# Layer norm, linear-state SGD recurrence and top-6 mixture-of-experts gating

A Trainium2 kernel in Tile, and a series of changes to it. Each change is traced through the code, then its result is given.

The kernel walks 64 tiles, each holding 16 time steps of 8 batch rows on 128 partitions, and for each tile runs eight expert pairs on the tensor engine. Layer norm, Gram products, gates and a block-triangular solve are prepared ahead of use, in groups of 1, 1, 2 and then 4 tiles; `errors_1`, `errors_2` and `update` carry the recurrent state, which accumulates in the PSUM tile `wt_ps` and is copied out as `wt_hi` and `wt_lo`. Operands are split into high and low F32R halves so that the matmuls keep precision. The table `events` places each piece of work in a (tile, pair) slot, numbered 8 times the tile plus the pair. The tensor and sync queues keep that program order, while the other engines are ordered by recorded data dependencies and by the tile slots of each tag.

## The reference

~~~python
import numpy as np
import jax
import jax.numpy as jnp
def _softmax(x, axis=-1):
    return jax.nn.softmax(x, axis=axis)
def _gelu(x):
    return jax.nn.gelu(x, approximate=True)
def _silu(x):
    return jax.nn.silu(x)
def _sigmoid(x):
    return jax.nn.sigmoid(x)
def _layernorm(x, axis=-1, eps=1e-05):
    m = jnp.mean(x, axis=axis, keepdims=True)
    v = jnp.var(x, axis=axis, keepdims=True)
    return (x - m) / jnp.sqrt(v + eps)
def _scatter_add(tgt, idx, src, axis=0):
    return tgt.at[idx].add(src)
def _segment_sum(src, seg, n):
    return jax.ops.segment_sum(src, seg, n)
kernel_name = 'mk_recurrent_d1_jaxref_r4_e6d03b'
def setup_inputs(seed: int=0):
    np.random.seed(seed)
    _w = jnp.asarray
    def _L0_attn_setup():
        import jax, jax.numpy as jnp
        import numpy as np
        B, S, D = (8, 512, 256)
        key = jax.random.key(seed)
        k1, k2, k3, k4 = jax.random.split(key, 4)
        x = jax.random.normal(k1, (B, S, D), dtype=jnp.float32)
        W0 = jax.random.normal(k2, (D, D), dtype=jnp.float32) / jnp.sqrt(jnp.float32(D))
        Wkv = jax.random.normal(k3, (2 * D, D), dtype=jnp.float32) / jnp.sqrt(jnp.float32(D))
        bkv = jax.random.normal(k4, (2 * D,), dtype=jnp.float32) * 0.01
        eta = jnp.float32(0.1)
        return {'x': x, 'W0': W0, 'Wkv': Wkv, 'bkv': bkv, 'eta': eta}
    _L0_attn_in = _L0_attn_setup()
    def _L0_ffn_setup():
        import jax, jax.numpy as jnp
        import numpy as np
        HIDDEN = 256
        NUM_EXPERTS = 16
        TOP_K = 6
        EPS = 1e-10
        key = jax.random.key(seed)
        k1, k2, k3, k4 = jax.random.split(key, 4)
        tokens = jax.random.normal(k1, (4, 512, HIDDEN), dtype=jnp.float32)
        bound = 1.0 / np.sqrt(HIDDEN)
        router_w = jax.random.uniform(k2, (NUM_EXPERTS, HIDDEN), jnp.float32, -bound, bound)
        router_b = jax.random.uniform(k3, (NUM_EXPERTS,), jnp.float32, -bound, bound)
        expert_w = jax.random.normal(k4, (NUM_EXPERTS, HIDDEN, HIDDEN), dtype=jnp.float32) / np.sqrt(HIDDEN)
        return {'tokens': tokens, 'router_w': router_w, 'router_b': router_b, 'expert_w': expert_w}
    _L0_ffn_in = _L0_ffn_setup()
    _d = {'L0_attn_x': _L0_attn_in['x'], 'L0_attn_W0': _L0_attn_in['W0'], 'L0_attn_Wkv': _L0_attn_in['Wkv'], 'L0_attn_bkv': _L0_attn_in['bkv'], 'L0_attn_eta': _L0_attn_in['eta'], 'L0_ffn_router_w': _L0_ffn_in['router_w'], 'L0_ffn_router_b': _L0_ffn_in['router_b'], 'L0_ffn_expert_w': _L0_ffn_in['expert_w']}
    _x0 = _d['L0_attn_x']
    _d['L0_attn_x'] = jax.random.normal(jax.random.fold_in(jax.random.key(seed), 1), (8, 1024, 256), dtype=_x0.dtype)
    del _x0
    return _d
def reference(L0_attn_x, L0_attn_W0, L0_attn_Wkv, L0_attn_bkv, L0_attn_eta, L0_ffn_router_w, L0_ffn_router_b, L0_ffn_expert_w):
    def _L0_attn_ref(x, W0, Wkv, bkv, eta):
        import jax, jax.numpy as jnp
        import numpy as np
        B, S, D = (8, 512, 256)
        b, s, d = x.shape
        v = jnp.einsum('bsd,ed->bse', x, Wkv[d:, :]) + bkv[d:]
        scale = 2.0 / (b * d)
        def step(W, inp):
            xt, vt = inp
            y = xt @ W.T
            err = y - vt
            gW = scale * (err.T @ xt)
            return (W - eta * gW, y)
        xs = jnp.swapaxes(x, 0, 1)
        vs = jnp.swapaxes(v, 0, 1)
        _, ys = jax.lax.scan(step, W0, (xs, vs))
        return jnp.swapaxes(ys, 0, 1)
    def _L0_ffn_ref(tokens, router_w, router_b, expert_w):
        import jax, jax.numpy as jnp
        import numpy as np
        HIDDEN = 256
        NUM_EXPERTS = 16
        TOP_K = 6
        EPS = 1e-10
        B, S, H = tokens.shape
        E = expert_w.shape[0]
        T = B * S
        logits = jnp.einsum('bsh,eh->bse', tokens, router_w) + router_b
        probs = jax.nn.softmax(logits, axis=-1)
        top_p, top_i = jax.lax.top_k(probs, TOP_K)
        top_p = top_p / (jnp.sum(top_p, axis=-1, keepdims=True) + EPS)
        x = tokens.reshape(T, H)
        flat_i = top_i.reshape(T, TOP_K)
        flat_p = top_p.reshape(T, TOP_K)
        gate = jnp.zeros((T, E), dtype=flat_p.dtype)
        gate = gate.at[jnp.arange(T)[:, None], flat_i].add(flat_p)
        acc = jnp.maximum(jnp.sum(gate, axis=-1), EPS)
        out = jnp.zeros_like(x)
        for e in range(E):
            out = out + x @ expert_w[e] * gate[:, e:e + 1]
        out = (out / acc[:, None]).reshape(B, S, H)
        out = out + EPS * jnp.sum(top_p, axis=-1, keepdims=True)
        return out
    x = L0_attn_x
    xn = _layernorm(x, axis=-1)
    s = _L0_attn_ref(xn, L0_attn_W0, L0_attn_Wkv, L0_attn_bkv, L0_attn_eta)
    g = _silu(_L0_ffn_ref(xn, L0_ffn_router_w, L0_ffn_router_b, L0_ffn_expert_w))
    x = x + s * g
    return x
_drawn_inputs = setup_inputs
def setup_inputs(seed=0):
    import zlib
    import numpy as np
    out = dict(_drawn_inputs(seed))
    spreads = {}
    factors = {'L0_attn_bkv': 200.0}
    for name, (base, spread) in spreads.items():
        noise = np.random.default_rng([zlib.crc32(name.encode()), seed]).standard_normal(out[name].shape)
        drawn = base * np.exp(spread * noise) if base else spread * noise
        out[name] = jnp.asarray(drawn.astype(out[name].dtype))
    for name, factor in factors.items():
        out[name] = (out[name] * factor).astype(out[name].dtype)
    return out
~~~

## The kernel

This version passes the check below.

~~~python
from contextlib import ExitStack
import concourse.bass as bass
import concourse.tile as tile
from concourse import mybir
from concourse.masks import make_identity
from concourse._compat import with_exitstack
F32 = mybir.dt.float32
F32R = mybir.dt.float32r
AF = mybir.ActivationFunctionType
ALU = mybir.AluOpType
AX = mybir.AxisListType
PSUM = bass.MemoryType.PSUM
P = 128
Q = 32
TOP_K = 6
LN_EPS = 1e-5
EPS = 1e-10
ABSENT = -3.0e38
TAKEN = 3.0e38
GROUP = 4
AHEAD = 5
BY_PE = 4
ON_ACT = (1, 3, 5, 7, 9, 11)
@with_exitstack
def ttt_moe_kernel(
    ctx: ExitStack,
    tc: tile.TileContext,
    x: bass.AP,
    w0: bass.AP,
    wkv: bass.AP,
    bkv: bass.AP,
    eta: bass.AP,
    router_w: bass.AP,
    router_b: bass.AP,
    expert_w: bass.AP,
    out: bass.AP,
):
    nc = tc.nc
    B, S, D = x.shape
    NE = router_w.shape[0]
    KD = D // P
    TS = P // B
    NT = S // TS
    NPAIR = NE // 2
    NVR = D + NE
    NQ = P // Q
    assert D == 2 * P and TS * B == P and NT * TS == S and B == 8 and TS == 16
    const = ctx.enter_context(tc.tile_pool(name="const", bufs=1))
    state = ctx.enter_context(tc.tile_pool(name="state", bufs=2))
    xin = ctx.enter_context(tc.tile_pool(name="xin", bufs=10))
    prep = ctx.enter_context(tc.tile_pool(name="prep", bufs=AHEAD + 1))
    group = ctx.enter_context(tc.tile_pool(name="group", bufs=2))
    work = ctx.enter_context(tc.tile_pool(name="work", bufs=2))
    small = ctx.enter_context(tc.tile_pool(name="small", bufs=4))
    dram = ctx.enter_context(tc.tile_pool(name="dram", bufs=3, space=bass.MemoryType.DRAM))
    ps_misc = ctx.enter_context(tc.tile_pool(name="ps_misc", bufs=2, space=PSUM))
    ps_solve = ctx.enter_context(tc.tile_pool(name="ps_solve", bufs=1, space=PSUM))
    ps_exp = ctx.enter_context(tc.tile_pool(name="ps_exp", bufs=3, space=PSUM))
    ps_rec = ctx.enter_context(tc.tile_pool(name="ps_rec", bufs=1, space=PSUM))
    counts = [1, 1, 2]
    while sum(counts) < NT:
        counts.append(min(GROUP, NT - sum(counts)))
    where = []
    for n, c in enumerate(counts):
        where += [(n, sum(counts[:n]), j) for j in range(c)]
    x_tiles = {}
    def load(i):
        if i % 2 == 0:
            x_tiles[i // 2] = xin.tile([P, KD, D], F32, tag="in", name=f"x_{i // 2}")
        nc.sync.dma_start(
            out=x_tiles[i // 2][:, i % 2, :],
            in_=x[:, i * TS : (i + 1) * TS, :].rearrange("b t d -> t b d"),
        )
    def x_tile(i):
        return x_tiles[i // 2][:, i % 2, :]
    def solving(name):
        return ps_solve.tile([P, 512], F32, tag="solve", name=name)
    def misc(name):
        return ps_misc.tile([P, 512], F32, tag="misc", name=name)
    raws = {}
    def fetch_expert(e):
        raws[e] = xin.tile([P, KD, D], F32, tag="in", name=f"raw_{e}")
        nc.sync.dma_start(out=raws[e], in_=expert_w[e].rearrange("(k p) f -> p k f", p=P))
    load(0)
    r_raw = const.tile([NE, D], F32)
    nc.sync.dma_start(out=r_raw, in_=router_w)
    w_raw = const.tile([P, 2 * KD, D], F32)
    nc.sync.dma_start(out=w_raw[:, KD:, :], in_=wkv[D:, :].rearrange("(c p) d -> p c d", p=P))
    fetch_expert(0)
    fetch_expert(1)
    bias = const.tile([P, NVR], F32)
    nc.sync.dma_start(out=bias[:, D:], in_=router_b.partition_broadcast(P))
    eta_sb = const.tile([P, 1], F32)
    nc.sync.dma_start(out=eta_sb, in_=eta.partition_broadcast(P))
    fetch_expert(2)
    fetch_expert(3)
    nc.sync.dma_start(out=bias[:, :D], in_=bkv[D:].partition_broadcast(P))
    ident = const.tile([P, P], F32)
    make_identity(nc, ident)
    neg_half = const.tile([P, 1], F32)
    nc.gpsimd.memset(neg_half, -0.5)
    def split(hi, lo, src, engine=None):
        nc.scalar.copy(hi, src)
        (engine or nc.vector).tensor_sub(lo, src, hi.bitcast(F32))
    w_vr = [const.tile([P, KD, NVR], F32R, tag=f"w_vr{n}", name=f"w_vr{n}") for n in range(2)]
    def transpose_w():
        for k in range(KD):
            t = misc(f"wtr_{k}")
            for c in range(KD):
                nc.tensor.transpose(
                    t[:, c * P : (c + 1) * P], w_raw[:, KD + c, k * P : (k + 1) * P], ident
                )
            nc.tensor.transpose(t[:, D : D + NE], r_raw[:, k * P : (k + 1) * P], ident[:NE, :NE])
            split(w_vr[0][:, k, :], w_vr[1][:, k, :], t[:, :NVR])
    wt_ps = ps_rec.tile([P, KD * D], F32, tag="wt_ps", name="wt_ps")
    def new_state(i):
        hi = state.tile([P, KD, D], F32R, tag="wt_hi", name=f"wt_hi_{i}")
        lo = state.tile([P, KD, D], F32R, tag="wt_lo", name=f"wt_lo_{i}")
        split(hi.rearrange("p k e -> p (k e)"), lo.rearrange("p k e -> p (k e)"), wt_ps)
        return hi, lo
    def first_state():
        for n in range(2 * KD):
            k, c = n // KD, n % KD
            nc.tensor.matmul(
                wt_ps[:, k * D + c * P : k * D + (c + 1) * P],
                lhsT=w_raw[:, c, k * P : (k + 1) * P], rhs=ident,
                start=(n == 0), stop=True, skip_group_check=True,
            )
        return new_state(0)
    we = [const.tile([P, KD, NE, D], F32R, tag=f"we{n}", name=f"we{n}") for n in range(2)]
    def split_experts(pair):
        for e in (2 * pair, 2 * pair + 1):
            split(we[0][:, :, e, :], we[1][:, :, e, :], raws.pop(e), nc.gpsimd if e % 2 else nc.vector)
    def at(b, size=Q):
        return slice(b * size, (b + 1) * size)
    class Prepared:
        pass
    tiles = {}
    def layernorm(i):
        q = tiles[i] = Prepared()
        xt = x_tile(i)
        st = small.tile([P, nc.vector.BN_STATS_DIM], F32, tag="st", name=f"st_{i}")
        nc.vector.bn_stats(st, xt)
        mv = small.tile([P, nc.vector.BN_AGGR_DIM], F32, tag="mv", name=f"mv_{i}")
        nc.vector.bn_aggr(mv, st)
        ve = small.tile([P, 1], F32, tag="ve", name=f"ve_{i}")
        nc.gpsimd.tensor_scalar_add(ve, mv[:, 1:2], LN_EPS)
        rstd = small.tile([P, 1], F32, tag="rstd", name=f"rstd_{i}")
        nc.gpsimd.tensor_tensor(rstd, ve, neg_half, ALU.pow)
        q.xn = work.tile([P, D], F32, tag="xn", name=f"xn_{i}", bufs=3)
        nc.vector.tensor_scalar(q.xn, xt, mv[:, 0:1], rstd, ALU.subtract, ALU.mult)
        if i < BY_PE:
            return
        q.xT = work.tile([P, KD * P], F32, tag="xT", name=f"xT_{i}", bufs=3)
        xr = work.tile([P, D], F32, tag="xr", name=f"xr_{i}")
        nc.vector.transpose(
            xr.rearrange("p (c k t) -> p k c t", c=NQ, k=KD),
            q.xn.rearrange("p (k c t) -> p k c t", c=NQ, k=KD),
        )
        bounce = dram.tile([NQ, Q, NQ, KD * Q], F32, tag="bounce", name=f"bounce_{i}")
        nc.sync.dma_start(out=bounce.rearrange("b d c f -> (b d) (c f)"), in_=xr)
        for c in range(NQ):
            nc.sync.dma_start(
                out=q.xT[at(c), :].rearrange("p (b f) -> p b f", b=NQ),
                in_=bounce[:, :, c, :].rearrange("b d f -> d b f"),
            )
    def transpose_x(i):
        q = tiles[i]
        q.xT_two = prep.tile([P, KD, 2, P], F32R, tag="xT_two", name=f"xT_two_{i}")
        q.xT_hi, q.xT_lo = q.xT_two[:, :, 0, :], q.xT_two[:, :, 1, :]
        if i < BY_PE:
            t = misc(f"xtr_{i}")
            for k in range(KD):
                nc.tensor.transpose(t[:, k * P : (k + 1) * P], q.xn[:, k * P : (k + 1) * P], ident)
            split(q.xT_hi, q.xT_lo, t[:, : KD * P].rearrange("p (k t) -> p k t", k=KD))
        else:
            hi, lo = (a.rearrange("p k (b t) -> p k b t", b=NQ) for a in (q.xT_hi, q.xT_lo))
            split(hi, lo, q.xT.rearrange("p (b k t) -> p k b t", b=NQ, k=KD))
        q.xn_hi = prep.tile([P, D], F32R, tag="xn_hi", name=f"xn_hi_{i}")
        q.xn_lo = prep.tile([P, D], F32R, tag="xn_lo", name=f"xn_lo_{i}")
        split(q.xn_hi, q.xn_lo, q.xn, nc.gpsimd)
    def accumulate(o, hi, lo, rhs_hi, rhs_lo, first=True, **kw):
        terms = [t for a, b, r in zip(hi, lo, rhs_hi) for t in ((a, r), (b, r))]
        terms += zip(hi, rhs_lo)
        for m, (a, b) in enumerate(terms):
            nc.tensor.matmul(
                o, lhsT=a, rhs=b, start=first and m == 0, stop=(m == len(terms) - 1), **kw
            )
    def project(i, g, j):
        q = tiles[i]
        gram = misc(f"gram_{i}")
        for k in range(KD):
            nc.tensor.matmul(
                gram[:, : 2 * P], lhsT=q.xT_hi[:, k, :],
                rhs=q.xT_two[:, k, :, :].rearrange("p n t -> p (n t)"),
                start=(k == 0), stop=(k == KD - 1), skip_group_check=True,
            )
        q.gram, q.cross = gram, work.tile([P, P], F32R, tag="cross", name=f"cross_{i}")
        nc.scalar.copy(q.cross, gram[:, P : 2 * P])
        vr = misc(f"vr_{i}")
        accumulate(
            vr[:, :NVR],
            [q.xT_hi[:, k, :] for k in range(KD)], [q.xT_lo[:, k, :] for k in range(KD)],
            [w_vr[0][:, k, :] for k in range(KD)], [w_vr[1][:, k, :] for k in range(KD)],
        )
        nc.vector.tensor_add(g.lg[:, j, :NE], vr[:, D:NVR], bias[:, D:])
        q.vr = vr
    def project_end(i, g, j):
        q = tiles[i]
        nc.tensor.matmul(
            q.gram[:, :P], lhsT=q.cross, rhs=ident_r, start=False, stop=True, skip_group_check=True
        )
        q.hv = prep.tile([P, D], F32, tag="hv", name=f"hv_{i}")
        nc.vector.scalar_tensor_tensor(
            q.hv, q.vr[:, :D], -0.5, half_b, op0=ALU.mult, op1=ALU.subtract
        )
        xx = work.tile([P, P], F32, tag="xx", name=f"xx_{i}")
        nc.vector.tensor_add(xx, q.gram[:, :P], q.cross.bitcast(F32))
        nc.vector.tensor_mul(g.a[:, j, :, :], xx.unsqueeze(1).broadcast_to([P, 2, P]), masks)
    layernorm(0)
    transpose_w()
    ident_r = const.tile([P, P], F32R)
    nc.scalar.copy(ident_r, ident)
    ident_q = const.tile([P, Q], F32)
    for b in range(NQ):
        nc.scalar.copy(ident_q[at(b), :], ident[at(b), at(b)])
    neg_c = const.tile([P, 1], F32)
    nc.vector.tensor_scalar_mul(neg_c, eta_sb, -2.0 / (B * D))
    half_b = const.tile([P, D], F32)
    nc.scalar.mul(half_b, bias[:, :D], 0.5)
    ones = const.tile([P, P], F32)
    nc.gpsimd.memset(ones, 1.0)
    keep = const.tile([P, 2, P], F32)
    nc.gpsimd.affine_select(
        out=keep[:, 0, :], in_=ones, compare_op=ALU.is_ge, fill=0.0, base=-B,
        pattern=[[-B, TS], [0, B]], channel_multiplier=1,
    )
    nc.gpsimd.affine_select(
        out=keep[:, 1, :], in_=ones, compare_op=ALU.is_gt, fill=0.0, base=0,
        pattern=[[B, TS], [0, B]], channel_multiplier=-1,
    )
    masks = const.tile([P, 2, P], F32)
    nc.vector.tensor_scalar_mul(masks, keep, neg_c)
    u_full, t_half = [], []
    for n in range(2):
        u = const.tile([P, GROUP, P], F32, tag=f"u_{n}", name=f"u_{n}")
        nc.gpsimd.memset(u, 0.0)
        u_full.append(u)
        t = const.tile([P, GROUP // 2, P // 2], F32, tag=f"t_{n}", name=f"t_{n}")
        nc.gpsimd.memset(t, 0.0)
        t_half.append(t)
    stores = {}
    def open_group(n, first, count):
        m, j = first // GROUP, first % GROUP
        if j == 0:
            store = stores[m] = Prepared()
            store.a = group.tile([P, GROUP, 2, P], F32, tag="a", name=f"a_{m}")
            store.lg = group.tile([P, GROUP, NE + 2], F32, tag="lg", name=f"lg_{m}")
            nc.gpsimd.memset(store.lg[:, :, NE:], ABSENT)
            store.u, store.t = u_full[m % 2], t_half[m % 2]
            store.u_hi = group.tile([P, GROUP, P], F32R, tag="u_hi", name=f"u_hi_{m}")
            store.u_lo = group.tile([P, GROUP, P], F32R, tag="u_lo", name=f"u_lo_{m}")
            for name in ("q1", "q2", "uq", "tq", "z"):
                setattr(store, name, group.tile([P, GROUP, Q], F32, tag=name, name=f"{name}_{m}", bufs=1))
            store.z2 = group.tile([P, GROUP // 2, P // 2], F32, tag="z2", name=f"z2_{m}", bufs=1)
        g = Prepared()
        g.n, g.first, g.count = n, first, count
        for name, t in vars(stores[m]).items():
            if name in ("t", "z2"):
                setattr(g, name, t)
            else:
                setattr(g, name, t[:, j : j + count])
        g.halves = []
        for odd in range(2):
            js = [n for n in range(count) if (j + n) % 2 == odd]
            if js:
                g.halves.append((odd, slice(js[0], js[-1] + 1, 2), slice((j + js[0]) // 2, (j + js[-1]) // 2 + 1)))
        g.half_of = [((j + n) % 2, (j + n) // 2) for n in range(count)]
        return g
    def gates(g):
        n, c = g.n, g.count
        def wide(name, w=NE, bufs=2):
            return group.tile([P, GROUP, w], F32, tag=name, name=f"{name}_{n}", bufs=bufs)[:, :c, :]
        def narrow(name):
            return group.tile([P, GROUP], F32, tag=name, name=f"{name}_{n}", bufs=4)[:, :c]
        lg, top, d, ex = g.lg, wide("top", 8), wide("d"), wide("ex")
        marked, chosen, gate = wide("marked", NE + 2), wide("chosen"), wide("gate", bufs=4)
        for j in range(c):
            nc.vector.max(top[:, j, :], lg[:, j, :NE])
        nc.vector.tensor_sub(d, lg[:, :, :NE], top[:, :, 0:1].broadcast_to([P, c, NE]))
        nc.vector.memset(top[:, :, TOP_K:], ABSENT)
        nc.scalar.activation(ex, d, AF.Exp)
        for j in range(c):
            nc.vector.match_replace(
                marked[:, j, :], in_to_replace=top[:, j, :], in_values=lg[:, j, :], imm_value=TAKEN
            )
        s_all, s_top, den, r_den = narrow("s_all"), narrow("s_top"), narrow("den"), narrow("r_den")
        total, acc, eps_sum = narrow("total"), narrow("acc"), narrow("eps_sum")
        nc.vector.tensor_reduce(s_all, ex, AX.X, ALU.add)
        nc.vector.scalar_tensor_tensor(
            chosen, marked[:, :, :NE], TAKEN, ex, op0=ALU.is_equal, op1=ALU.mult
        )
        nc.vector.tensor_reduce(s_top, chosen, AX.X, ALU.add)
        nc.vector.scalar_tensor_tensor(den, s_all, EPS, s_top, op0=ALU.mult, op1=ALU.add)
        nc.vector.reciprocal(r_den, den)
        nc.vector.tensor_mul(total, s_top, r_den)
        nc.vector.scalar_tensor_tensor(acc, total, EPS, den, op0=ALU.max, op1=ALU.mult)
        nc.vector.reciprocal(acc, acc)
        nc.vector.tensor_mul(gate, chosen, acc.unsqueeze(2).broadcast_to([P, c, NE]))
        nc.vector.tensor_scalar_mul(eps_sum, total, EPS)
        for j in range(c):
            q = tiles[g.first + j]
            q.gate, q.eps_sum = gate[:, j, :], eps_sum[:, j : j + 1]
            q.u_hi, q.u_lo = g.u_hi[:, j, :], g.u_lo[:, j, :]
    def step_q(g, name, rhs, out):
        c = g.count
        ps = solving(f"{name}_ps_{g.n}")
        for j in range(c):
            for b in range(P // Q):
                nc.tensor.matmul(
                    ps[at(b), j * Q : (j + 1) * Q], lhsT=g.a[at(b), j, 0, at(b)],
                    rhs=rhs[at(b), j, :], start=True, stop=True, skip_group_check=True,
                )
        nc.vector.tensor_add(
            out, ps[:, : c * Q].rearrange("p (j q) -> p j q", q=Q),
            ident_q.unsqueeze(1).broadcast_to([P, c, Q]),
        )
    def solve_0(g):
        c = g.count
        for b in range(P // Q):
            nc.vector.tensor_add(
                g.q1[at(b)], g.a[at(b), :, 1, at(b)],
                ident_q[at(b), :].unsqueeze(1).broadcast_to([Q, c, Q]),
            )
    def solve_1(g):
        step_q(g, "q2", g.q1, g.q2)
    def solve_2(g):
        c = g.count
        step_q(g, "uq", g.q2, g.uq)
        nc.vector.transpose(
            g.tq.rearrange("p j q -> p (j q)"), g.uq.rearrange("p j q -> p (j q)")
        )
        for b in range(P // Q):
            nc.scalar.copy(g.u[at(b), :, at(b)], g.uq[at(b)])
        for odd, js, ms in g.halves:
            for b in range(2):
                nc.scalar.copy(g.t[at(2 * odd + b), ms, at(b)], g.tq[at(b), js])
    def solve_3(g):
        c = g.count
        ps = solving(f"z_ps_{g.n}")
        for j in range(c):
            o = slice(j * Q, (j + 1) * Q)
            for a, b in ((0, 1), (2, 3)):
                nc.tensor.matmul(
                    ps[at(a), o], lhsT=g.a[at(b), j, 0, at(a)], rhs=g.uq[at(b), j, :],
                    start=True, stop=True, skip_group_check=True,
                )
            nc.tensor.matmul(
                ps[at(1), o], lhsT=g.a[at(0), j, 1, at(1)], rhs=g.tq[at(0), j, :],
                start=True, stop=True, skip_group_check=True,
            )
        nc.scalar.copy(
            g.z[: 3 * Q].rearrange("p j q -> p (j q)"), ps[: 3 * Q, : c * Q]
        )
    def solve_4(g):
        c = g.count
        ps = solving(f"y_ps_{g.n}")
        for j in range(c):
            o = slice(j * Q, (j + 1) * Q)
            for b, lhs in ((0, g.tq), (2, g.tq), (1, g.uq)):
                nc.tensor.matmul(
                    ps[at(b), o], lhsT=lhs[at(b), j, :], rhs=g.z[at(b), j, :],
                    start=True, stop=True, skip_group_check=True,
                )
        y = ps[:, : c * Q].rearrange("p (j q) -> p j q", q=Q)
        for b in (0, 2):
            nc.scalar.copy(g.u[at(b), :, at(b + 1)], y[at(b)])
        for odd, js, ms in g.halves:
            nc.scalar.copy(g.t[at(2 * odd + 1), ms, at(0)], y[at(1), js])
    H = P // 2
    def solve_5(g):
        ps = solving(f"z2_ps_{g.n}").rearrange("p (m h) -> p m h", h=H)
        for j, (odd, m) in enumerate(g.half_of):
            nc.tensor.matmul(
                ps[at(odd, H), m, :], lhsT=g.a[H:, j, 0, :H], rhs=g.u[H:, j, H:],
                start=True, stop=True, skip_group_check=True,
            )
        for odd, js, ms in [(None, None, slice(0, g.count // 2))] if g.count == GROUP else g.halves:
            rows = slice(0, P) if odd is None else at(odd, H)
            nc.scalar.copy(g.z2[rows, ms, :], ps[rows, ms, :])
    def solve_6(g):
        ps = solving(f"y2_ps_{g.n}").rearrange("p (m h) -> p m h", h=H)
        for odd, m in g.half_of:
            nc.tensor.matmul(
                ps[at(odd, H), m, :], lhsT=g.t[at(odd, H), m, :], rhs=g.z2[at(odd, H), m, :],
                start=True, stop=True, skip_group_check=True,
            )
        for odd, js, ms in g.halves:
            nc.scalar.copy(g.u[:H, js, H:], ps[at(odd, H), ms, :])
        split(g.u_hi, g.u_lo, g.u)
    solve = [solve_1, solve_2, solve_3, solve_4, solve_5, solve_6]
    def errors_1(i):
        q = tiles[i]
        q.pe = ps_rec.tile([P, 2 * D], F32, tag="pe", name=f"pe_{i}")
        hi, lo = wt
        accumulate(
            q.pe[:, :D],
            [q.xT_hi[:, k, :] for k in range(KD)], [q.xT_lo[:, k, :] for k in range(KD)],
            [hi[:, k, :] for k in range(KD)], [lo[:, k, :] for k in range(KD)],
        )
        q.p = work.tile([P, D], F32, tag="p", name=f"p_{i}")
        nc.vector.scalar_tensor_tensor(
            q.p, q.hv, 2.0, q.pe[:, :D], op0=ALU.mult, op1=ALU.add
        )
        q.p_hi = work.tile([P, D], F32R, tag="p_hi", name=f"p_hi_{i}")
        q.p_lo = work.tile([P, D], F32R, tag="p_lo", name=f"p_lo_{i}")
        split(q.p_hi, q.p_lo, q.p)
    def errors_2(i):
        q = tiles[i]
        e = q.pe[:, D:]
        accumulate(e, [q.u_hi], [q.u_lo], [q.p_hi], [q.p_lo])
        q.step_hi = work.tile([P, D], F32R, tag="step_hi", name=f"step_hi_{i}")
        nc.scalar.mul(q.step_hi, e, neg_c)
        q.step_lo = work.tile([P, D], F32R, tag="step_lo", name=f"step_lo_{i}")
        nc.vector.scalar_tensor_tensor(
            q.step_lo, e, neg_c, q.step_hi.bitcast(F32), op0=ALU.mult, op1=ALU.subtract
        )
        q.hy = work.tile([P, D], F32, tag="hy", name=f"hy_{i}")
        nc.vector.scalar_tensor_tensor(q.hy, e, 0.5, q.hv, op0=ALU.mult, op1=ALU.subtract)
    def update(i):
        nonlocal wt
        q = tiles[i]
        for k in range(KD):
            kk = slice(k * P, (k + 1) * P)
            accumulate(
                wt_ps[:, k * D : (k + 1) * D],
                [q.xn_hi[:, kk]], [q.xn_lo[:, kk]], [q.step_hi], [q.step_lo],
                first=False, skip_group_check=True,
            )
        wt = new_state(i + 1)
    def experts(i, pair):
        q = tiles[i]
        if pair == 0:
            q.mix = [None, None]
        h = ps_exp.tile([P, 2 * D], F32, tag="h", name=f"h_{i}_{pair}")
        two = slice(2 * pair, 2 * pair + 2)
        rhs = [
            [w[:, k, two, :].rearrange("p e f -> p (e f)") for k in range(KD)] for w in we
        ]
        accumulate(
            h, [q.xT_hi[:, k, :] for k in range(KD)], [q.xT_lo[:, k, :] for k in range(KD)], *rhs
        )
        for j in range(2):
            e = 2 * pair + j
            he, gate = h[:, j * D : (j + 1) * D], q.gate[:, e : e + 1]
            if e in ON_ACT:
                part = work.tile([P, D], F32, tag="part", name=f"part_{i}_{e}", bufs=3)
                nc.scalar.mul(part, he, gate)
                if q.mix[1] is not None:
                    new = work.tile([P, D], F32, tag="mix_1", name=f"mix_{i}_{e}", bufs=3)
                    nc.gpsimd.tensor_add(new, q.mix[1], part)
                    part = new
                q.mix[1] = part
            else:
                new = work.tile([P, D], F32, tag=f"mix_{j}", name=f"mix_{i}_{e}", bufs=3)
                if q.mix[j] is None:
                    nc.vector.tensor_scalar(new, he, gate, q.eps_sum, ALU.mult, ALU.add)
                else:
                    nc.vector.scalar_tensor_tensor(
                        new, he, gate, q.mix[j], op0=ALU.mult, op1=ALU.add
                    )
                q.mix[j] = new
    def finish(i):
        q = tiles[i]
        xt = x_tile(i)
        m = work.tile([P, D], F32, tag="m", name=f"m_{i}")
        nc.vector.tensor_add(m, q.mix[0], q.mix[1])
        th = work.tile([P, D], F32, tag="th", name=f"th_{i}")
        nc.scalar.activation(th, m, AF.Tanh, scale=0.5)
        my = work.tile([P, D], F32, tag="my", name=f"my_{i}")
        nc.gpsimd.tensor_mul(my, m, q.hy)
        o = work.tile([P, D], F32, tag="o", name=f"o_{i}")
        nc.vector.scalar_tensor_tensor(o, th, 1.0, my, op0=ALU.add, op1=ALU.mult)
        (nc.vector if i == NT - 1 else nc.gpsimd).tensor_add(o, o, xt)
        nc.sync.dma_start(
            out=out[:, i * TS : (i + 1) * TS, :].rearrange("b t d -> t b d"), in_=o
        )
    opened = {}
    def project_x(i):
        n, first, j = where[i]
        if n not in opened:
            opened[n] = open_group(n, first, counts[n])
        project(i, opened[n], j)
        if j == counts[n] - 1:
            gates(opened[n])
    def project_y(i):
        n, first, j = where[i]
        project_end(i, opened[n], j)
        if j == counts[n] - 1:
            solve_0(opened[n])
    def solve_x(n, m):
        solve[m](opened[n])
    events = {}
    def put(slot, pair, what, *args):
        events.setdefault((slot, pair), []).append((what, args))
    chain = {
        0: (3, 9, 10), 1: (13, 16, 18), 2: (21, 23, 25), 3: (27, 29, 31), 4: (33, 38, 40),
        5: (42, 45, 47), 6: (49, 51, 55),
    }
    for i in range(NT):
        spots = chain.get(i, (8 * i, 8 * i + 3, 8 * i + 5))
        for what, spot in zip((errors_1, errors_2, update), spots):
            if what is not update or i + 1 < NT:
                put(spot // 8, spot % 8, what, i)
        if i + 1 < NT:
            put(i + 1, 1, finish, i)
    solves = {
        0: (1, 2, 3, 4, 5, 6), 1: (9, 10, 12, 13, 13, 14), 2: (15, 17, 18, 19, 20, 21),
        3: (30, 31, 33, 34, 35, 36),
    }
    for n, c in enumerate(counts):
        f = 8 * sum(counts[:n])
        spots = solves.get(n, (f - 10, f - 8, f - 6, f - 4, f - 2, f))
        for m, spot in enumerate(spots):
            put(spot // 8, spot % 8, solve_x, n, m)
    preps = {1: 6, 2: 10, 3: 12, 4: 17, 5: 19, 6: 25, 7: 27, 8: 33, 9: 35}
    for i in range(1, NT):
        spot = preps.get(i, 8 * (i - AHEAD) + 1)
        norm, turn = {1: (1, 4), 2: (7, 9), 3: (8, 8)}.get(i, (spot - 10, spot - 1))
        fetch = max(4, spot - 21)
        if i >= BY_PE:
            put(fetch // 8, fetch % 8, load, i)
        put(norm // 8, norm % 8, layernorm, i)
        put(turn // 8, turn % 8, transpose_x, i)
        put(spot // 8, spot % 8, project_x, i)
        put((spot + 1) // 8, (spot + 1) % 8, project_y, i)
    ctx.enter_context(tc.manual_schedule(engines={mybir.EngineType.PE, mybir.EngineType.SP}))
    transpose_x(0)
    split_experts(0)
    load(1)
    for e in range(4, NE):
        fetch_expert(e)
        if e == 5:
            nc.sync.dma_start(out=w_raw[:, :KD, :], in_=w0.rearrange("(c p) d -> p c d", p=P))
        if e in (9, 11):
            load(2 if e == 9 else 3)
    project_x(0)
    project_y(0)
    for i in range(NT):
        for pair in range(NPAIR):
            if i == 0 and pair == 1:
                wt = first_state()
            for what, args in events.get((i, pair), []):
                what(*args)
            if i == 0 and pair + 1 < NPAIR:
                split_experts(pair + 1)
            experts(i, pair)
    finish(NT - 1)
_INS = [
    "L0_attn_x", "L0_attn_W0", "L0_attn_Wkv", "L0_attn_bkv", "L0_attn_eta",
    "L0_ffn_router_w", "L0_ffn_router_b", "L0_ffn_expert_w",
]
def kernel(**inputs):
    import numpy as _np
    import concourse.bacc as _bacc
    import concourse.tile as _tile
    from concourse import mybir as _mybir
    from concourse.bass_utils import run_bass_kernel_spmd as _run
    nc = _bacc.Bacc("TRN2", target_bir_lowering=False, num_devices=1)
    arrays, args = {}, []
    for name in _INS:
        a = _np.ascontiguousarray(_np.atleast_1d(_np.asarray(inputs[name])))
        arrays[f"in_{name}_dram"] = a
        args.append(
            nc.dram_tensor(f"in_{name}_dram", a.shape, _mybir.dt.from_np(a.dtype), kind="ExternalInput").ap()
        )
    shape = tuple(inputs["L0_attn_x"].shape)
    args.append(nc.dram_tensor("out_0_dram", shape, _mybir.dt.float32, kind="ExternalOutput").ap())
    with _tile.TileContext(nc, schedule_with_timeline_sim=True) as tc:
        ttt_moe_kernel(tc, *args)
    r = _run(nc, [arrays], core_ids=[0])
    return r.results[0]["out_0_dram"]
~~~

## The check

Each version is built for the chip and then run in the instruction-level simulator with its race detector on. The run must end, and the outputs must be finite and agree with the reference within bounds. A version can fail by a data race (a PSUM bank conflict among them), a semaphore race, a deadlock, NaN or inf, wrong values, a read of memory that it has not written, or a refusal by the build. The simulator fills memory that was never written with NaN and refuses most reads of bytes that still belong to an earlier tile. Tile gives a tile its slot at its first write; tiles of one tag take their slots in the order in which the code first writes them, while other ready work may be reordered; a deadlock over slots is found when the kernel is built.

## Change 1, to the kernel above

~~~diff
--- before.py
+++ after.py
@@ -1,4 +1,4 @@
-from contextlib import ExitStack
+from contextlib import ExitStack, nullcontext
 import concourse.bass as bass
 import concourse.tile as tile
 from concourse import mybir
@@ -20,6 +20,8 @@
 GROUP = 4
 AHEAD = 5
 BY_PE = 4
+BY_ACT = 8
+BY_PE_GRAM = 8
 ON_ACT = (1, 3, 5, 7, 9, 11)
 @with_exitstack
 def ttt_moe_kernel(
@@ -148,7 +150,12 @@
         rstd = small.tile([P, 1], F32, tag="rstd", name=f"rstd_{i}")
         nc.gpsimd.tensor_tensor(rstd, ve, neg_half, ALU.pow)
         q.xn = work.tile([P, D], F32, tag="xn", name=f"xn_{i}", bufs=3)
-        nc.vector.tensor_scalar(q.xn, xt, mv[:, 0:1], rstd, ALU.subtract, ALU.mult)
+        if i < BY_ACT:
+            shift = small.tile([P, 1], F32, tag="shift", name=f"shift_{i}")
+            nc.vector.scalar_tensor_tensor(shift, mv[:, 0:1], -1.0, rstd, op0=ALU.mult, op1=ALU.mult)
+            nc.scalar.activation(q.xn, xt, AF.Identity, bias=shift, scale=rstd)
+        else:
+            nc.vector.tensor_scalar(q.xn, xt, mv[:, 0:1], rstd, ALU.subtract, ALU.mult)
         if i < BY_PE:
             return
         q.xT = work.tile([P, KD * P], F32, tag="xT", name=f"xT_{i}", bufs=3)
@@ -195,8 +202,23 @@
                 rhs=q.xT_two[:, k, :, :].rearrange("p n t -> p (n t)"),
                 start=(k == 0), stop=(k == KD - 1), skip_group_check=True,
             )
-        q.gram, q.cross = gram, work.tile([P, P], F32R, tag="cross", name=f"cross_{i}")
-        nc.scalar.copy(q.cross, gram[:, P : 2 * P])
+        q.gram = gram
+        if i < BY_PE_GRAM:
+            q.cross = work.tile([P, P], F32R, tag="cross", name=f"cross_{i}")
+            nc.scalar.copy(q.cross, gram[:, P : 2 * P])
+        else:
+            turned = work.tile([P, P], F32, tag="turned", name=f"turned_{i}")
+            kept = work.tile([P, P], F32, tag="kept", name=f"kept_{i}")
+            nc.scalar.copy(kept, gram[:, P : 2 * P])
+            nc.vector.transpose(turned, kept)
+            q.cross = work.tile([P, P], F32, tag="cross_t", name=f"cross_t_{i}")
+            for c in range(NQ):
+                nc.sync.dma_start(
+                    out=q.cross[at(c), :].rearrange("p (b f) -> p b f", b=NQ),
+                    in_=turned[:, at(c)].rearrange("(b d) f -> d b f", b=NQ),
+                )
+            q.xx = work.tile([P, P], F32, tag="xx", name=f"xx_{i}")
+            nc.vector.tensor_add(q.xx, gram[:, :P], kept)
         vr = misc(f"vr_{i}")
         accumulate(
             vr[:, :NVR],
@@ -207,16 +229,22 @@
         q.vr = vr
     def project_end(i, g, j):
         q = tiles[i]
-        nc.tensor.matmul(
-            q.gram[:, :P], lhsT=q.cross, rhs=ident_r, start=False, stop=True, skip_group_check=True
-        )
+        if i < BY_PE_GRAM:
+            nc.tensor.matmul(
+                q.gram[:, :P], lhsT=q.cross, rhs=ident_r, start=False, stop=True, skip_group_check=True
+            )
+        with tc.high_priority() if j == g.count - 1 else nullcontext():
+            if i < BY_PE_GRAM:
+                xx = work.tile([P, P], F32, tag="xx", name=f"xx_{i}")
+                nc.vector.tensor_add(xx, q.gram[:, :P], q.cross.bitcast(F32))
+            else:
+                xx = work.tile([P, P], F32, tag="xx2", name=f"xx2_{i}")
+                nc.gpsimd.tensor_add(xx, q.xx, q.cross)
+            nc.vector.tensor_mul(g.a[:, j, :, :], xx.unsqueeze(1).broadcast_to([P, 2, P]), masks)
         q.hv = prep.tile([P, D], F32, tag="hv", name=f"hv_{i}")
         nc.vector.scalar_tensor_tensor(
             q.hv, q.vr[:, :D], -0.5, half_b, op0=ALU.mult, op1=ALU.subtract
         )
-        xx = work.tile([P, P], F32, tag="xx", name=f"xx_{i}")
-        nc.vector.tensor_add(xx, q.gram[:, :P], q.cross.bitcast(F32))
-        nc.vector.tensor_mul(g.a[:, j, :, :], xx.unsqueeze(1).broadcast_to([P, 2, P]), masks)
     layernorm(0)
     transpose_w()
     ident_r = const.tile([P, P], F32R)
@@ -492,12 +520,14 @@
             opened[n] = open_group(n, first, counts[n])
         project(i, opened[n], j)
         if j == counts[n] - 1:
-            gates(opened[n])
+            with tc.high_priority() if n < 2 else nullcontext():
+                gates(opened[n])
     def project_y(i):
         n, first, j = where[i]
         project_end(i, opened[n], j)
         if j == counts[n] - 1:
-            solve_0(opened[n])
+            with tc.high_priority():
+                solve_0(opened[n])
     def solve_x(n, m):
         solve[m](opened[n])
     events = {}
@@ -508,7 +538,8 @@
         5: (42, 45, 47), 6: (49, 51, 55),
     }
     for i in range(NT):
-        spots = chain.get(i, (8 * i, 8 * i + 3, 8 * i + 5))
+        late = 1 if i % GROUP == GROUP - 2 else 0
+        spots = chain.get(i, (8 * i, 8 * i + 3, 8 * i + 5 + late))
         for what, spot in zip((errors_1, errors_2, update), spots):
             if what is not update or i + 1 < NT:
                 put(spot // 8, spot % 8, what, i)
~~~

The change normalizes early tiles on the scalar engine, replaces the transposing matmul from tile 8 on with a block transpose plus SBUF-to-SBUF DMAs, raises some priorities and delays some updates. Two things are to be checked: whether each DMA reading `turned[:, at(c)]` as "d b f" addresses the intended partitions, and whether the added `kept`, `turned`, `cross_t` and `xx2` slots fit in SBUF.

The vector transpose turns each 32×32 block in place, so block b of `q.cross[at(c), :]` needs rows 32b + d of `turned`. The view `"(b d) f -> d b f"` puts d in dim 0 and b, a step of 32 partitions, in dim 1. The Trainium skill, page "DMA: Bandwidth & Descriptors", states that an SBUF-side pattern takes its partition from dim 0 alone and applies later steps inside that partition's row. On the chip, blocks 1 to 3 would come from unrelated bytes.

The Trainium skill, page "SBUF — State Buffer", leaves 208 KiB per partition, 212,992 bytes, after the DMA scratch. `const` takes 86,048 (65,536 of it the two `we` tiles), `state` 8,192, `xin` 20,480, `prep` 30,720 and `group` 24,320, together 169,760. That leaves at most 43,232 for `work`.

The existing `work` tags sum to 39,936 bytes. `kept`, `turned`, `cross_t` and `xx2` each add two 512-byte slots, 4,096 in all, making 44,032. `work` does not fit, and pools are laid out in the build.

Verdict: the build refuses it.

Result: the version was refused by the build.

~~~text
ValueError: Not enough space for pool "work" with 43 kb per partition, max_allocated=0 in MemoryType.SB. There was 42.0625 kb per partition left
  Pool allocated at kernel.py:55
  line 611, in kernel: ttt_moe_kernel(tc, *args)
~~~

## Change 2, to the kernel above

~~~diff
--- before.py
+++ after.py
@@ -1,4 +1,4 @@
-from contextlib import ExitStack
+from contextlib import ExitStack, nullcontext
 import concourse.bass as bass
 import concourse.tile as tile
 from concourse import mybir
@@ -20,6 +20,8 @@
 GROUP = 4
 AHEAD = 5
 BY_PE = 4
+BY_ACT = 8
+BY_PE_GRAM = 8
 ON_ACT = (1, 3, 5, 7, 9, 11)
 @with_exitstack
 def ttt_moe_kernel(
@@ -148,7 +150,12 @@
         rstd = small.tile([P, 1], F32, tag="rstd", name=f"rstd_{i}")
         nc.gpsimd.tensor_tensor(rstd, ve, neg_half, ALU.pow)
         q.xn = work.tile([P, D], F32, tag="xn", name=f"xn_{i}", bufs=3)
-        nc.vector.tensor_scalar(q.xn, xt, mv[:, 0:1], rstd, ALU.subtract, ALU.mult)
+        if i < BY_ACT:
+            shift = small.tile([P, 1], F32, tag="shift", name=f"shift_{i}")
+            nc.vector.scalar_tensor_tensor(shift, mv[:, 0:1], -1.0, rstd, op0=ALU.mult, op1=ALU.mult)
+            nc.scalar.activation(q.xn, xt, AF.Identity, bias=shift, scale=rstd)
+        else:
+            nc.vector.tensor_scalar(q.xn, xt, mv[:, 0:1], rstd, ALU.subtract, ALU.mult)
         if i < BY_PE:
             return
         q.xT = work.tile([P, KD * P], F32, tag="xT", name=f"xT_{i}", bufs=3)
@@ -195,8 +202,20 @@
                 rhs=q.xT_two[:, k, :, :].rearrange("p n t -> p (n t)"),
                 start=(k == 0), stop=(k == KD - 1), skip_group_check=True,
             )
-        q.gram, q.cross = gram, work.tile([P, P], F32R, tag="cross", name=f"cross_{i}")
+        q.gram = gram
+        q.cross = work.tile([P, P], F32R, tag="cross", name=f"cross_{i}")
         nc.scalar.copy(q.cross, gram[:, P : 2 * P])
+        if i >= BY_PE_GRAM:
+            turned = work.tile([P, P], F32, tag="turned", name=f"turned_{i}")
+            nc.vector.transpose(turned, q.cross.bitcast(F32))
+            q.cross_t = work.tile([P, P], F32, tag="cross_t", name=f"cross_t_{i}")
+            for c in range(NQ):
+                nc.sync.dma_start(
+                    out=q.cross_t[at(c), :].rearrange("p (b f) -> p b f", b=NQ),
+                    in_=turned[:, at(c)].rearrange("(b d) f -> d b f", b=NQ),
+                )
+            q.xx = work.tile([P, P], F32, tag="xx", name=f"xx_{i}")
+            nc.vector.tensor_add(q.xx, gram[:, :P], q.cross.bitcast(F32))
         vr = misc(f"vr_{i}")
         accumulate(
             vr[:, :NVR],
@@ -207,16 +226,22 @@
         q.vr = vr
     def project_end(i, g, j):
         q = tiles[i]
-        nc.tensor.matmul(
-            q.gram[:, :P], lhsT=q.cross, rhs=ident_r, start=False, stop=True, skip_group_check=True
-        )
+        if i < BY_PE_GRAM:
+            nc.tensor.matmul(
+                q.gram[:, :P], lhsT=q.cross, rhs=ident_r, start=False, stop=True, skip_group_check=True
+            )
+        with tc.high_priority() if j == g.count - 1 else nullcontext():
+            if i < BY_PE_GRAM:
+                xx = work.tile([P, P], F32, tag="xx", name=f"xx_{i}")
+                nc.vector.tensor_add(xx, q.gram[:, :P], q.cross.bitcast(F32))
+            else:
+                xx = work.tile([P, P], F32, tag="xx2", name=f"xx2_{i}")
+                nc.gpsimd.tensor_add(xx, q.xx, q.cross_t)
+            nc.vector.tensor_mul(g.a[:, j, :, :], xx.unsqueeze(1).broadcast_to([P, 2, P]), masks)
         q.hv = prep.tile([P, D], F32, tag="hv", name=f"hv_{i}")
         nc.vector.scalar_tensor_tensor(
             q.hv, q.vr[:, :D], -0.5, half_b, op0=ALU.mult, op1=ALU.subtract
         )
-        xx = work.tile([P, P], F32, tag="xx", name=f"xx_{i}")
-        nc.vector.tensor_add(xx, q.gram[:, :P], q.cross.bitcast(F32))
-        nc.vector.tensor_mul(g.a[:, j, :, :], xx.unsqueeze(1).broadcast_to([P, 2, P]), masks)
     layernorm(0)
     transpose_w()
     ident_r = const.tile([P, P], F32R)
@@ -492,12 +517,14 @@
             opened[n] = open_group(n, first, counts[n])
         project(i, opened[n], j)
         if j == counts[n] - 1:
-            gates(opened[n])
+            with tc.high_priority() if n < 2 else nullcontext():
+                gates(opened[n])
     def project_y(i):
         n, first, j = where[i]
         project_end(i, opened[n], j)
         if j == counts[n] - 1:
-            solve_0(opened[n])
+            with tc.high_priority():
+                solve_0(opened[n])
     def solve_x(n, m):
         solve[m](opened[n])
     events = {}
@@ -508,7 +535,8 @@
         5: (42, 45, 47), 6: (49, 51, 55),
     }
     for i in range(NT):
-        spots = chain.get(i, (8 * i, 8 * i + 3, 8 * i + 5))
+        late = 1 if i % GROUP == GROUP - 2 else 0
+        spots = chain.get(i, (8 * i, 8 * i + 3, 8 * i + 5 + late))
         for what, spot in zip((errors_1, errors_2, update), spots):
             if what is not update or i + 1 < NT:
                 put(spot // 8, spot % 8, what, i)
~~~

The change normalizes early tiles on the scalar engine, obtains the transpose of `q.cross` from tile 8 on by a block transpose and SBUF-to-SBUF DMAs, raises some priorities and delays some updates. Two things are to be checked: whether all pools, with `turned`, `cross_t`, `xx2` and `shift` added, fit in SBUF, and whether the DMAs into `q.cross_t` read the intended partitions of `turned`.

A partition offers at most 208 KiB, 212,992 bytes: 224 KiB less 16 KiB of DMA scratch. `const` takes 86,048, `state` 8,192, `xin` 20,480, `prep` 30,720 and `group` 24,320, together 169,760. The existing `work` tags sum to 39,936; `turned`, `cross_t` and `xx2` add two 512-byte slots each, so `work` takes 43,008. That leaves at most 224 bytes.

`small` comes next with `bufs=4`. Its tags `st`, `mv`, `ve`, `rstd` and the added `shift` are each padded to 32 bytes per partition, so five tags of four slots need 640 bytes. `small` does not fit, and the build stops there.

The DMAs hold a second fault. `turned[:, at(c)].rearrange("(b d) f -> d b f", b=NQ)` steps 32 partitions in dim 1. The Trainium skill, page "DMA: Bandwidth & Descriptors", states that only dim 0 selects an SBUF partition, so on the chip blocks b = 1 to 3 would be read from other bytes of partitions 0 to 31. The pools are laid out in the build.

Verdict: the build refuses it.

Result: the version was refused by the build.

~~~text
ValueError: Not enough space for pool "small" with 0.625 kb per partition, max_allocated=0 in MemoryType.SB. There was 0.0625 kb per partition left
  Pool allocated at kernel.py:56
  line 608, in kernel: ttt_moe_kernel(tc, *args)
~~~

## Change 3, to the kernel above

~~~diff
--- before.py
+++ after.py
@@ -1,4 +1,4 @@
-from contextlib import ExitStack
+from contextlib import ExitStack, nullcontext
 import concourse.bass as bass
 import concourse.tile as tile
 from concourse import mybir
@@ -20,6 +20,7 @@
 GROUP = 4
 AHEAD = 5
 BY_PE = 4
+BY_ACT = 8
 ON_ACT = (1, 3, 5, 7, 9, 11)
 @with_exitstack
 def ttt_moe_kernel(
@@ -148,7 +149,12 @@
         rstd = small.tile([P, 1], F32, tag="rstd", name=f"rstd_{i}")
         nc.gpsimd.tensor_tensor(rstd, ve, neg_half, ALU.pow)
         q.xn = work.tile([P, D], F32, tag="xn", name=f"xn_{i}", bufs=3)
-        nc.vector.tensor_scalar(q.xn, xt, mv[:, 0:1], rstd, ALU.subtract, ALU.mult)
+        if i < BY_ACT:
+            shift = small.tile([P, 1], F32, tag="shift", name=f"shift_{i}")
+            nc.vector.scalar_tensor_tensor(shift, mv[:, 0:1], -1.0, rstd, op0=ALU.mult, op1=ALU.mult)
+            nc.scalar.activation(q.xn, xt, AF.Identity, bias=shift, scale=rstd)
+        else:
+            nc.vector.tensor_scalar(q.xn, xt, mv[:, 0:1], rstd, ALU.subtract, ALU.mult)
         if i < BY_PE:
             return
         q.xT = work.tile([P, KD * P], F32, tag="xT", name=f"xT_{i}", bufs=3)
@@ -210,13 +216,14 @@
         nc.tensor.matmul(
             q.gram[:, :P], lhsT=q.cross, rhs=ident_r, start=False, stop=True, skip_group_check=True
         )
+        xx = work.tile([P, P], F32, tag="xx", name=f"xx_{i}")
+        with tc.high_priority() if j == g.count - 1 else nullcontext():
+            nc.vector.tensor_add(xx, q.gram[:, :P], q.cross.bitcast(F32))
+            nc.vector.tensor_mul(g.a[:, j, :, :], xx.unsqueeze(1).broadcast_to([P, 2, P]), masks)
         q.hv = prep.tile([P, D], F32, tag="hv", name=f"hv_{i}")
         nc.vector.scalar_tensor_tensor(
             q.hv, q.vr[:, :D], -0.5, half_b, op0=ALU.mult, op1=ALU.subtract
         )
-        xx = work.tile([P, P], F32, tag="xx", name=f"xx_{i}")
-        nc.vector.tensor_add(xx, q.gram[:, :P], q.cross.bitcast(F32))
-        nc.vector.tensor_mul(g.a[:, j, :, :], xx.unsqueeze(1).broadcast_to([P, 2, P]), masks)
     layernorm(0)
     transpose_w()
     ident_r = const.tile([P, P], F32R)
@@ -492,12 +499,14 @@
             opened[n] = open_group(n, first, counts[n])
         project(i, opened[n], j)
         if j == counts[n] - 1:
-            gates(opened[n])
+            with tc.high_priority() if n < 2 else nullcontext():
+                gates(opened[n])
     def project_y(i):
         n, first, j = where[i]
         project_end(i, opened[n], j)
         if j == counts[n] - 1:
-            solve_0(opened[n])
+            with tc.high_priority():
+                solve_0(opened[n])
     def solve_x(n, m):
         solve[m](opened[n])
     events = {}
@@ -508,7 +517,8 @@
         5: (42, 45, 47), 6: (49, 51, 55),
     }
     for i in range(NT):
-        spots = chain.get(i, (8 * i, 8 * i + 3, 8 * i + 5))
+        late = 1 if i % GROUP == GROUP - 2 else 0
+        spots = chain.get(i, (8 * i, 8 * i + 3, 8 * i + 5 + late))
         for what, spot in zip((errors_1, errors_2, update), spots):
             if what is not update or i + 1 < NT:
                 put(spot // 8, spot % 8, what, i)
~~~

The change normalizes the first eight tiles on the scalar engine, raises the priority of some work in `project_end`, `gates` and `solve_0`, and moves some `update` calls one slot later. Two things are to be checked: whether the work under `tc.high_priority()` still waits for its inputs and tile slots, and whether every delayed `update` issues its new `wt` before the next `errors_1` reads it.

`tc.high_priority()` reorders ready work; the reads and writes inside it are still recorded. `tensor_add(xx, ...)` reads `q.gram` and `q.cross`, so it follows the accumulating matmul and the scalar copy, and `tensor_mul` follows the add. Tag `xx` has two slots filled in code order; each is freed by an earlier tile's `tensor_mul`. The raised `gates` calls are n = 0 and 1, the first two tiles of the two-slot tags `top`, `d`, `ex`, `marked` and `chosen`, so their slots are fresh. For a four-tile group starting at slot f from 64 on, `solve_1` reads one-slot `q1` at f - 10, and the next group's `solve_0` rewrites it at f + 18. Each of these releases lies earlier in the code than the write needing it.

`late` is 1 when `i % GROUP` is 2, and `chain` overrides tiles up to 6, so it acts on tiles 10, 14, ..., 62. `errors_2(i)` stands at 8i + 3, `update(i)` now at 8i + 6, and `errors_1(i + 1)` at 8i + 8. `update` rebinds `wt` two slots before that read, and the new state tiles have two slots per tag.

Verdict: it passes the check.

Result: the version passed the check.

## Change 4, on top of change 3

This one passes the check and is taken as given; later changes start from it.

~~~diff
--- before.py
+++ after.py
@@ -21,6 +21,7 @@
 AHEAD = 5
 BY_PE = 4
 BY_ACT = 8
+BY_PE_GRAM = 8
 ON_ACT = (1, 3, 5, 7, 9, 11)
 @with_exitstack
 def ttt_moe_kernel(
@@ -149,12 +150,7 @@
         rstd = small.tile([P, 1], F32, tag="rstd", name=f"rstd_{i}")
         nc.gpsimd.tensor_tensor(rstd, ve, neg_half, ALU.pow)
         q.xn = work.tile([P, D], F32, tag="xn", name=f"xn_{i}", bufs=3)
-        if i < BY_ACT:
-            shift = small.tile([P, 1], F32, tag="shift", name=f"shift_{i}")
-            nc.vector.scalar_tensor_tensor(shift, mv[:, 0:1], -1.0, rstd, op0=ALU.mult, op1=ALU.mult)
-            nc.scalar.activation(q.xn, xt, AF.Identity, bias=shift, scale=rstd)
-        else:
-            nc.vector.tensor_scalar(q.xn, xt, mv[:, 0:1], rstd, ALU.subtract, ALU.mult)
+        nc.vector.tensor_scalar(q.xn, xt, mv[:, 0:1], rstd, ALU.subtract, ALU.mult)
         if i < BY_PE:
             return
         q.xT = work.tile([P, KD * P], F32, tag="xT", name=f"xT_{i}", bufs=3)
@@ -201,8 +197,16 @@
                 rhs=q.xT_two[:, k, :, :].rearrange("p n t -> p (n t)"),
                 start=(k == 0), stop=(k == KD - 1), skip_group_check=True,
             )
-        q.gram, q.cross = gram, work.tile([P, P], F32R, tag="cross", name=f"cross_{i}")
+        q.gram = gram
+        q.cross = work.tile([P, P], F32R, tag="cross", name=f"cross_{i}")
         nc.scalar.copy(q.cross, gram[:, P : 2 * P])
+        if i >= BY_PE_GRAM:
+            turned = work.tile([P, P], F32, tag="turned", name=f"turned_{i}", bufs=1)
+            nc.vector.transpose(turned, q.cross.bitcast(F32))
+            q.passing = dram.tile([NQ, Q, NQ, Q], F32, tag="passing", name=f"passing_{i}")
+            nc.sync.dma_start(out=q.passing.rearrange("b d c f -> (b d) (c f)"), in_=turned)
+            q.xx = work.tile([P, P], F32, tag="xx", name=f"xx_{i}")
+            nc.vector.tensor_add(q.xx, gram[:, :P], q.cross.bitcast(F32))
         vr = misc(f"vr_{i}")
         accumulate(
             vr[:, :NVR],
@@ -213,12 +217,24 @@
         q.vr = vr
     def project_end(i, g, j):
         q = tiles[i]
-        nc.tensor.matmul(
-            q.gram[:, :P], lhsT=q.cross, rhs=ident_r, start=False, stop=True, skip_group_check=True
-        )
-        xx = work.tile([P, P], F32, tag="xx", name=f"xx_{i}")
+        if i < BY_PE_GRAM:
+            nc.tensor.matmul(
+                q.gram[:, :P], lhsT=q.cross, rhs=ident_r, start=False, stop=True, skip_group_check=True
+            )
+        else:
+            cross_t = work.tile([P, P], F32, tag="cross_t", name=f"cross_t_{i}")
+            for c in range(NQ):
+                nc.sync.dma_start(
+                    out=cross_t[at(c), :].rearrange("p (b f) -> p b f", b=NQ),
+                    in_=q.passing[:, :, c, :].rearrange("b d f -> d b f"),
+                )
         with tc.high_priority() if j == g.count - 1 else nullcontext():
-            nc.vector.tensor_add(xx, q.gram[:, :P], q.cross.bitcast(F32))
+            if i < BY_PE_GRAM:
+                xx = work.tile([P, P], F32, tag="xx", name=f"xx_{i}")
+                nc.vector.tensor_add(xx, q.gram[:, :P], q.cross.bitcast(F32))
+            else:
+                xx = work.tile([P, P], F32, tag="xx2", name=f"xx2_{i}")
+                nc.gpsimd.tensor_add(xx, q.xx, cross_t)
             nc.vector.tensor_mul(g.a[:, j, :, :], xx.unsqueeze(1).broadcast_to([P, 2, P]), masks)
         q.hv = prep.tile([P, D], F32, tag="hv", name=f"hv_{i}")
         nc.vector.scalar_tensor_tensor(
@@ -415,7 +431,7 @@
             [q.xT_hi[:, k, :] for k in range(KD)], [q.xT_lo[:, k, :] for k in range(KD)],
             [hi[:, k, :] for k in range(KD)], [lo[:, k, :] for k in range(KD)],
         )
-        q.p = work.tile([P, D], F32, tag="p", name=f"p_{i}")
+        q.p = work.tile([P, D], F32, tag="p", name=f"p_{i}", bufs=1)
         nc.vector.scalar_tensor_tensor(
             q.p, q.hv, 2.0, q.pe[:, :D], op0=ALU.mult, op1=ALU.add
         )
@@ -530,7 +546,7 @@
     }
     for n, c in enumerate(counts):
         f = 8 * sum(counts[:n])
-        spots = solves.get(n, (f - 10, f - 8, f - 6, f - 4, f - 2, f))
+        spots = solves.get(n, (f - 7, f - 6, f - 4, f - 3, f - 1, f))
         for m, spot in enumerate(spots):
             put(spot // 8, spot % 8, solve_x, n, m)
     preps = {1: 6, 2: 10, 3: 12, 4: 17, 5: 19, 6: 25, 7: 27, 8: 33, 9: 35}
~~~

## Change 5, on top of change 4

~~~diff
--- before.py
+++ after.py
@@ -150,7 +150,12 @@
         rstd = small.tile([P, 1], F32, tag="rstd", name=f"rstd_{i}")
         nc.gpsimd.tensor_tensor(rstd, ve, neg_half, ALU.pow)
         q.xn = work.tile([P, D], F32, tag="xn", name=f"xn_{i}", bufs=3)
-        nc.vector.tensor_scalar(q.xn, xt, mv[:, 0:1], rstd, ALU.subtract, ALU.mult)
+        if i < BY_ACT:
+            shift = small.tile([P, 1], F32, tag="shift", name=f"shift_{i}")
+            nc.vector.scalar_tensor_tensor(shift, mv[:, 0:1], -1.0, rstd, op0=ALU.mult, op1=ALU.mult)
+            nc.scalar.activation(q.xn, xt, AF.Identity, bias=shift, scale=rstd)
+        else:
+            nc.vector.tensor_scalar(q.xn, xt, mv[:, 0:1], rstd, ALU.subtract, ALU.mult)
         if i < BY_PE:
             return
         q.xT = work.tile([P, KD * P], F32, tag="xT", name=f"xT_{i}", bufs=3)
@@ -515,8 +520,7 @@
             opened[n] = open_group(n, first, counts[n])
         project(i, opened[n], j)
         if j == counts[n] - 1:
-            with tc.high_priority() if n < 2 else nullcontext():
-                gates(opened[n])
+            gates(opened[n])
     def project_y(i):
         n, first, j = where[i]
         project_end(i, opened[n], j)
~~~

The change computes the normalized rows of the first eight tiles with a scalar-engine `Identity` activation and issues every `gates` call at ordinary priority. Two things are to be checked: whether the activation with `bias=shift` and `scale=rstd` gives the same `q.xn` as the subtract-and-multiply form, and whether `gates` can still obtain its slots and deliver `q.gate` and `q.eps_sum` before `experts` reads them.

`shift` is written by `scalar_tensor_tensor(shift, mv[:, 0:1], -1.0, rstd, op0=ALU.mult, op1=ALU.mult)`, which gives minus mean times `rstd`. The scalar engine computes func(scale * in + bias), so `AF.Identity` yields `rstd` * x - mean * `rstd`, equal to (x - mean) * `rstd` up to rounding. The activation waits for both operands as recorded reads. `shift` raises `small` to five tags of four 32-byte slots, 640 bytes. The pools before `work` take 169,760 bytes and `work` takes 41,472, so all fit in about 208 KiB.

`gates(opened[n])` is issued in the `project_x` of a group's last tile: before the loop for n = 0, then at slots 6, 12 and 27, and at f - 15 for later groups starting at slot f. The first `experts` of those groups stand at slots 0, 8, 16, 32 and f, so each write of `q.gate` and `q.eps_sum` precedes its reads, which wait on it at any priority. `top`, `d`, `ex`, `marked` and `chosen` are released inside one call. `gate` has four slots: group 0 last reads its own at slot 7, and group 4 writes at 49.

Verdict: it passes the check.

Result: the version passed the check.
